# Shifted-patch embedding, causal twelve-head attention and a routed expert layer

A Trainium2 kernel in raw Bass, and a series of changes to it. Each change is traced through the code, then its result is given.

The kernel embeds shifted image patches as 2 × 256 tokens of width 192, runs causal attention over 12 heads in six units of four heads, and adds an expert layer chosen by a router. The Pool, Scalar, Vector and Tensor engines walk the same list `ORDER` and each issues its own part of a stage, so the stages form one schedule spread over the queues. PSUM holds two three-bank `big` buffers and two one-bank `small` buffers; the lists `BIG` and `SMALL`, derived from `ORDER`, give each use its buffer and its index there. The Tensor engine waits in `big_ready` and `ready` for the `read_by` count of the buffer's previous use, and readers wait for `big_full`, `small_full` or a finer count such as `qk_full`. Activations and weights are split into high and low parts such as `xs`, `halves` and `w1_hi`/`w1_lo`, with semaphores ordering the Scalar, Vector and Pool engines that write them.

## The inputs

The reference program's inputs, by name, type and shape:

~~~text
x: float32 [2, 3, 64, 64]
L0_tok_ln_gamma: float32 [144]
L0_tok_ln_beta: float32 [144]
L0_tok_W: float32 [144, 192]
L0_tok_b: float32 [192]
L0_attn_W_attn: float32 [192, 576]
L0_attn_b_attn: float32 [576]
L0_attn_W_proj: float32 [192, 192]
L0_attn_b_proj: float32 [192]
L0_ffn_router_w: float32 [192, 4]
L0_ffn_router_b: float32 [4]
L0_ffn_w1: float32 [4, 192, 192]
L0_ffn_b1: float32 [4, 192]
L0_ffn_w2: float32 [4, 192, 192]
L0_ffn_b2: float32 [4, 192]
~~~

## The kernel

This version passes the check below. Parts that the changes do not touch are left out, as marked.

~~~python
import concourse.bass as bass
from concourse import mybir
from contextlib import ExitStack
def vit_tower(nc, x, tok_gamma, tok_beta, tok_w, tok_b, w_attn, b_attn, w_proj, b_proj,
              router_w, router_b, w1, b1, w2, b2, out):
    fp32 = mybir.dt.float32
    fp32r = mybir.dt.float32r
    bf16 = mybir.dt.bfloat16
    ALU = mybir.AluOpType
    ACT = mybir.ActivationFunctionType
    AX = mybir.AxisListType
    P = 128
    B, C, IMG, _ = x.shape
    PATCH = 4
    SHIFT = PATCH // 2
    G = IMG // PATCH
    ROWS = C * PATCH
    KINDS = 3
    FK = ROWS * PATCH
    F = KINDS * FK
    FB = F - P
    D = tok_w.shape[1]
    DB = D - P
    S = G * G
    TPB = S // P
    NT = B * TPB
    TOK = B * S
    H = 12
    HS = D // H
    HG = 4
    NG = H // HG
    UNITS = B * NG
    PAIRS = H // 2
    SLOT = 4 * HS
    NE, HID = router_w.shape[1], w1.shape[2]
    NH = NE * HID
    HC = NH // P
    TOK_EPS = 1e-5
    EPS = 1e-5
    SCALE = float(HS) ** -0.5
    MASKED = -1e30
    START = (36,)
    FILL = {"tok_t": (0, 2, 0, 0), "tok": (0, 13, 0, 0), "x2_t": (0, 2)}
    STEADY = {("max_t", 0): (("pv", 0), 4),
              ("qkv", 3): (("pv", 0), 4)}
    OFF = float(2 ** 30)
    ctx = ExitStack()
    with ctx:
        def sb(name, shape, dt=fp32):
            return ctx.enter_context(nc.sbuf_tensor(name, shape, dt))
        def sem(name):
            return ctx.enter_context(nc.semaphore(name))
# ... lines 53 to 109 left out
        recip = sb("recip", [P, 2, P])
        ctx_t = sb("ctx_t", [P, B, NG, P])
        best = sb("best", [P, NT])
        tie = sb("tie", [P, NT, NE])
        onehot = sb("onehot", [P, NT, NE])
        onehot_t = sb("onehot_t", [NE, TOK], fp32r)
        others_t = sb("others_t", [NE + 2, TOK], fp32r)
        hidden = sb("hidden", [P, B, HC, S])
        skip = sb("skip", [P, NT, D])
        result = sb("result", [P, NT, D])
        big = [ctx.enter_context(nc.psum_tensor(f"big{i}", [P, 3 * 512], fp32)) for i in range(2)]
        small = [ctx.enter_context(nc.psum_tensor(f"small{i}", [P, 512], fp32)) for i in range(2)]
        ORDER = []
        ORDER += [(stage, int(n)) for stage, n in (use.split() for use in (
            "tok_t 0, tok_t 1, tok 0, tok 1, split 0, x2_t 0, x2_t 1, tok_t 2, tok_t 3, qkv 0, qkv 1, low 0, tok 2, tok 3, v 0, low 1,"
            "v 1, xn 1, turn 0, turn 1, split 1,"
            "scores 0, x2_t 2, x2_t 3, qkv 2, low 2, v 2, max_t 0, scores 1, expo 0, qkv 3, low 3, v 3, max_t 1, turn 2, scores 2, turn 3, pv 0, max_t 2, expo 1, weights 0,"
            "scores 3, expo 2, weights 1, pv 1, max_t 3, scores 4, expo 3, weights 2, pv 2, max_t 4, scores 5, expo 4,"
            "proj 0, max_t 5, norm 0, split 2, pv 3, expo 5, pv 4, x3_t 0, pv 5, route 0, hidden 0, proj 1, more 0,"
            "onehot_t 0, more 1, mask 0, mask 1, mask 2, norm 1, split 3, y 0, x3_t 1, y 1, route 1, hidden 1, onehot_t 1,"
            "more 2, mask 3, mask 4, more 3, mask 5, y 2, y 3").split(","))]
        BIG = [use for use in ORDER if use[0] in ("qkv", "turn", "scores", "expo", "x3_t", "hidden")]
        def small_bank(use):
            if use[0] in ("tok_t", "tok", "x2_t", "y"):
                return use[1] % 2
            return int(use[0] == "pv" and use[1] not in (NG, UNITS - 1) or
                       use in (("max_t", UNITS - 1), ("route", 0), ("onehot_t", 0)))
        SMALL = [[use for use in ORDER if use not in BIG and use[0] not in ("v", "low", "xn", "split", "weights", "norm", "more", "mask") and small_bank(use) == w]
                 for w in range(2)]
        def big_use(what):
            n = BIG.index(what)
            return n % 2, n // 2
        def small_use(what):
            w = 0 if what in SMALL[0] else 1
            return w, SMALL[w].index(what)
        img_in, up_in, zero_in = sem("img_in"), sem("up_in"), sem("zero_in")
        first_in = sem("first_in")
        pad_done = sem("pad_done")
        patches_done = sem("patches_done")
        tokens_in = [sem(f"tokens_in{t}") for t in range(NT)]
        tokw_in, qkvw_in, projw_in, rw_in = sem("tokw_in"), sem("qkvw_in"), sem("projw_in"), sem("rw_in")
        projb_in, h_biased = sem("projb_in"), sem("h_biased")
        w1_in, w2_in = sem("w1_in"), sem("w2_in")
        gb_in = sem("gb_in")
        consts = sem("consts")
# ... lines 155 to 193 left out
        def cols(t):
            return slice(P * t, P * t + P)
        def regroup(queue, t):
            i0 = B * (G // TPB) * (t % TPB) + t // TPB
            queue.dma_start(tokens[:, t, :],
                            patches[i0:i0 + B * (G // TPB) - 1:B, :, :]).then_inc(tokens_in[t], 16)
        def load_chunks(queue, dst, rows, done, blocks=1):
            for c, p0, r0, r1 in ((0, 0, 0, P), (1, 0, P, D), (1, DB, 0, DB), (2, 0, DB, D)):
                d = dst[p0:p0 + r1 - r0, c, :]
                if blocks > 1:
                    d = d.rearrange("d (e n) -> d e n", e=blocks)
                queue.dma_start(d, rows(slice(r0, r1))).then_inc(done, 16)
        @block.sync
        def _(sp):
# ... lines 208 to 221 left out
            for i in range(2):
                sp.dma_start(qkv_bias[i:i + 1, :].bitcast(fp32), bias_parts[:, i, 0:NB1].bitcast(fp32)).then_inc(bias_rows, 16)
                sp.dma_start(r_bias[i:i + 1, :].bitcast(fp32), bias_parts[0:NE, i, NB1 + NB2:].bitcast(fp32)).then_inc(bias_rows, 16)
            sp.dma_start(projb[:], b_proj.rearrange("(a n) -> a n", a=1).to_broadcast([P, D])).then_inc(projb_in, 16)
            load_chunks(sp, rw, lambda r: router_w[r], rw_in)
            w1_v = w1.rearrange("e d n -> d e n")
            load_chunks(sp, w1_sb, lambda r: w1_v[r], w1_in, NE)
            sp.dma_start(w2_sb[:], w2.rearrange("e n d -> (e n) d").rearrange("(c p) d -> p c d", p=P))\
                .then_inc(w2_in, 16)
            sp.dma_start(b2_sb[:], b2).then_inc(w2_in, 16)
            sp.wait_ge(proj_zero, 1)
            heads = w_proj.rearrange("(g j d) n -> j d g n", g=NG, j=HG)
            for j in range(HG):
                for i in range(TPB):
                    p0 = HS * (TPB * j + i)
                    sp.dma_start(projw[p0:p0 + HS, :, i, :], heads[j]).then_inc(projw_in, 16)
            sp.wait_ge(hid_set, 1)
            for i in range(2):
# ... lines 240 to 246 left out
        def _(pool):
            step = [0]
            def link(ins):
                step[0] += 1
                ins.then_inc(pool_step, 1)
                pool.wait_ge(pool_step, step[0])
            link(nc.gpsimd.memset(ident[:], 0.0))
            link(nc.gpsimd.affine_select(out=ident[:], in_=ident[:], compare_op=ALU.not_equal, fill=1.0,
                                         base=0, pattern=[[-1, P]], channel_multiplier=1))
            nc.gpsimd.tensor_copy(ident_b[:], ident[:]).then_inc(idents, 1)
            link(nc.gpsimd.memset(minus_half[:], -0.5))
            link(nc.gpsimd.memset(later[:], 0.0))
            nc.gpsimd.affine_select(out=later[:], in_=later[:], compare_op=ALU.is_ge, fill=MASKED,
                                    base=0, pattern=[[-1, P]], channel_multiplier=1).then_inc(consts, 1)
            link(nc.gpsimd.memset(ones[:], 0.0))
            nc.gpsimd.memset(ones[:, 1, :], 1.0).then_inc(consts, 1)
            nc.gpsimd.memset(bias_in[:], 0.0).then_inc(bias_zero, 1)
            pool.wait_ge(bias_zero, 1)
            with nc.allow_non_contiguous_dma(reason="small vectors"):
                pool.dma_start(bias_in[:, 0:NB1], b_attn.rearrange("(p c) -> p c", c=NB1)).then_inc(bias_loaded, 16)
                pool.dma_start(bias_in[:, NB1:NB1 + NB2],
                               b1.rearrange("e n -> (e n)").rearrange("(p c) -> p c", c=NB2)).then_inc(bias_loaded, 16)
                pool.dma_start(bias_in[0:NE, NB1 + NB2:], router_b.rearrange("(p c) -> p c", c=1))\
                    .then_inc(bias_loaded, 16)
            pool.wait_ge(patches_done, 4)
            regroup(pool, 3)
            n_rstd = [0]
            def rstds(b):
                n_rstd[0] += 1
                pool.wait_ge(var_done, n_rstd[0])
                s = slice(TPB * b, TPB * b + TPB)
                nc.gpsimd.tensor_tensor(rstd[:, s], var_eps[:, s], minus_half[:], ALU.pow).then_inc(rstd_done, 1)
            def causal(u):
                pool.wait_ge(exp_done, u + 1)
                on = probs[:, u % 2, 0:HG * S].rearrange("p (g q) -> p g q", g=HG)[:, :, 0:P]
                off = probs[:, u % 2, HG * S:].rearrange("p (g q) -> p g q", g=HG)
                for blk in (on, off):
                    nc.gpsimd.affine_select(out=blk, in_=blk, compare_op=ALU.is_ge, fill=0.0, base=0,
                                            pattern=[[0, HG], [1, P]], channel_multiplier=-1)\
                        .then_inc(causal_done, 1)
            def skips(b):
                pool.wait_ge(xn_done, 2 * NT + TPB * b + TPB)
                s = slice(TPB * b, TPB * b + TPB)
                nc.gpsimd.tensor_tensor(skip[:, s, :], h[:, s, :], xn[:, s, 0:D], ALU.add)\
                    .then_inc(skip_done, 1)
            def low_halves(lo, w, hi, c):
                return nc.gpsimd.tensor_tensor(lo[:, c, :], w[:, c, :], hi[:, c, :].bitcast(fp32), ALU.subtract)
            rstds(0)
            rstds(1)
            plain = halves[:].bitcast(fp32)
            nc.gpsimd.memset(plain[:, :, 0:H, 0, :], 0.0).then_inc(slots_set, 1)
            nc.gpsimd.memset(plain[:, :, H:2 * H, 0, 2:HS], 0.0).then_inc(slots_set, 1)
            nc.gpsimd.memset(plain[:, :, H:2 * H, 0, 0:2], 1.0).then_inc(slots_set, 1)
            for stage, n in ORDER:
                if stage == "expo":
                    causal(n)
                if stage == "tok" and n % TPB == TPB - 1:
                    rstds(n // TPB)
                    if n > TPB:
                        nc.gpsimd.memset(projw[:], 0.0).then_inc(proj_zero, 1)
                    if n < TPB:
                        pool.wait_ge(qkvw_hi_done, 1)
                        low_halves(qkvw_lo, qkvw, qkvw_hi, 0).then_inc(qkvw_lo_done, 1)
                if stage == "qkv" and n == 0:
                    nc.gpsimd.memset(max_parts[:].bitcast(fp32), 0.0).then_inc(consts, 1)
                    link(nc.gpsimd.memset(expert_rows[:], 0.0))
                    ev = expert_rows[:].rearrange("e (f n) -> e f n", f=NE)
                    nc.gpsimd.affine_select(out=ev, in_=ev, compare_op=ALU.not_equal, fill=OFF, base=0,
                                            pattern=[[-1, NE], [0, HID]], channel_multiplier=1).then_inc(consts, 1)
                    for e in range(NE):
                        link(nc.gpsimd.memset(first_wins[:, :, e:e + 1], float(NE - e)))
                if (stage, n) == ("weights", 0):
                    pool.wait_ge(projb_in, 16)
                    for b in range(B):
                        pool.wait_ge(xn_done, NT + TPB * b + TPB)
                        s = slice(TPB * b, TPB * b + TPB)
                        nc.gpsimd.tensor_tensor(h[:, s, :], h[:, s, :], projb[:].unsqueeze(1).to_broadcast([P, TPB, D]),
                                                ALU.add).then_inc(h_biased, 1)
                    pool.wait_ge(weights_hi, 2)
                    for c in range(2):
                        low_halves(rw_lo, rw, rw_hi, c).then_inc(weights_lo, 1)
                    nc.gpsimd.tensor_tensor(b2_lo[:], b2_sb[:], b2_hi[:].bitcast(fp32), ALU.subtract)\
                        .then_inc(weights_lo, 1)
                if stage == "weights" and n < 2:
                    pool.wait_ge(weights_hi, 3 + n)
                    low_halves(w1_lo, w1_sb, w1_hi, n).then_inc(weights_lo, 1)
                if stage == "proj":
                    rstds(n)
                    skips(n)
        @block.scalar
        def _(act):
            def affine_in(n, vec):
                planes = vec.rearrange("(q c a) -> c q a", c=F // 16, a=1)
                with nc.allow_non_contiguous_dma(reason="a small vector"):
                    act.dma_start(gb_a[:, n:n + 1], planes[0:P // 16]).then_inc(gb_in, 16)
                    act.dma_start(gb_b[0:FB, n:n + 1], planes[P // 16:]).then_inc(gb_in, 16)
            for b in range(B):
                rows = x[b, :, SHIFT:IMG - SHIFT, :].rearrange("c (i r) w -> i c (r w)", r=PATCH)
                act.dma_start(img_up[B + b:B * G:B, :, :].rearrange("i (c r) w -> i c (r w)", c=C),
                              rows).then_inc(up_in, 16)
            affine_in(0, tok_gamma)
            act.wait_ge(patches_done, 4)
            regroup(act, 1)
            affine_in(1, tok_beta)
            act.wait_ge(warm_set, 1)
            nc.scalar.activation(first_act[:], warm[:, 0:1], ACT.Identity)
            def small_in(what):
                w, n = small_use(what)
                act.wait_ge(small_full[w], n + 1)
                return w
            def tok_turned(t):
                w = small_in(("tok_t", t))
                nc.scalar.activation(ft_a[:, cols(t)], small[w][:, 0:P], ACT.Identity, bias=gb_a[:, 1:2],
                                     scale=gb_a[:, 0:1]).then_inc(ft_done, 1)
            def turned_copy(t):
                w = small_in(("x2_t", t))
                nc.scalar.activation(xt[:, :, cols(t)], small[w][:, 0:3 * P].rearrange("p (c q) -> p c q", c=3),
                                     ACT.Copy).then_inc(x2t_done, 1)
            def x_high(n):
                for t in range(TPB * (n % B), TPB * (n % B) + TPB):
                    act.wait_ge(xn_done, NT * (1 + n // B) + t + 1)
                    nc.scalar.activation(xs[:, t, 0, :], xn[:, t, :], ACT.Copy).then_inc(xhi_done, 1)
            def split_high(t):
                a, n = big_use(("qkv", t))
                act.wait_ge(qk_full, t + 1)
                if t >= 2:
                    a2, n2 = big_use(("turn", t - 2))
                    act.wait_ge(big_full[a2], n2 + 1)
                q = big[a][:, 0:D].rearrange("p (n d) -> p n d", n=H)
                k = big[a][:, D:2 * D].rearrange("p (n d) -> p n d", n=H)
                nc.scalar.activation(halves[:, t % 2, 0:H, 1:3, :], q.unsqueeze(2).to_broadcast([P, H, 2, HS]),
                                     ACT.Copy).then_inc(hi_done, 1)
                nc.scalar.activation(halves[:, t % 2, H:2 * H, 1:4:2, :],
                                     k.unsqueeze(2).to_broadcast([P, H, 2, HS]), ACT.Copy).then_inc(hi_done, 1)
            def values_in(t):
                a, n = big_use(("qkv", t))
                act.wait_ge(big_full[a], n + 1)
                v = big[a][:, 512:512 + D].rearrange("p (n d) -> p n d", n=H)
                nc.scalar.activation(v_aug[:, t, 1:2 * H:2, :], v, ACT.Copy).then_inc(v_done, 1)
            def turned_halves(t):
                a, m = big_use(("turn", t))
                for g in (0, 2):
                    if g == 0:
                        act.wait_ge(turn_full, 2 * t + 1)
                    else:
                        act.wait_ge(big_full[a], m + 1)
                    nc.scalar.activation(qk_t[:, g, :, cols(t)],
                                         big[a][:, 512 * g:512 * g + 512].rearrange("p (n q) -> p n q", n=4),
                                         ACT.Copy).then_inc(turned[g], 1)
            def max_rows(u):
                w = small_in(("max_t", u))
                b, g = u // NG, u % NG
                for r0 in (0, SLOT):
                    nc.scalar.activation(qk_t[r0:r0 + 2, g, 0:2, S * b:S * b + S],
                                         small[w][r0:r0 + 2, :].rearrange("p (n q) -> p n q", n=2),
                                         ACT.Copy).then_inc(maxt_done, 1)
            def exps(u):
                a, n = big_use(("expo", u))
                act.wait_ge(big_full[a], n + 1)
                if u >= 2:
                    w, m = small_use(("pv", u - 2))
                    act.wait_ge(small_full[w], m + 1)
                nc.scalar.activation(probs[:, u % 2, :], big[a][:, :], ACT.Exp, scale=SCALE).then_inc(exp_done, 1)
            def gelu(n):
                b, c = n // (HC // 2), n % (HC // 2) * 2
                a, _ = big_use(("hidden", b))
                act.wait_ge(hidden_full, n + 1)
                nc.scalar.activation(hidden[:, b, c:c + 2, :],
                                     big[a][:, S * c:S * (c + 2)].rearrange("p (c q) -> p c q", c=2),
                                     ACT.Gelu).then_inc(hidden_done, 1)
            def qkvw_high(c):
                nc.scalar.activation(qkvw_hi[:, c, :], qkvw[:, c, :], ACT.Copy).then_inc(qkvw_hi_done, 1)
            act.wait_ge(gb_in, 16 * 4)
            act.wait_ge(ones_set, 2)
            for stage, n in ORDER:
                if stage == "tok_t":
                    tok_turned(n)
                if (stage, n) == ("tok_t", 1):
                    act.wait_ge(qkvw_in, 16 * 4)
                    qkvw_high(0)
                    qkvw_high(1)
                if stage == "weights":
                    if n == 0:
                        act.wait_ge(rw_in, 16 * 4)
                        nc.scalar.activation(rw_hi[:], rw[:], ACT.Copy).then_inc(weights_hi, 1)
                        act.wait_ge(w2_in, 16 * 2)
                        nc.scalar.activation(b2_hi[:], b2_sb[:], ACT.Copy).then_inc(weights_hi, 1)
                        act.wait_ge(w1_in, 16 * 4)
                    nc.scalar.activation(w1_hi[:, n, :], w1_sb[:, n, :], ACT.Copy).then_inc(weights_hi, 1)
                if stage == "split":
                    x_high(n)
                if (stage, n) == ("split", 0):
                    qkvw_high(2)
                if stage == "tok" and n >= TPB:
                    w = small_in(("tok", n))
                    act.wait_ge(stats_done, NT + n + 1)
                    nc.scalar.activation(h[:, n, :], small[w][:, 0:D], ACT.Copy).then_inc(h_in, 1)
                if stage == "x2_t":
                    turned_copy(n)
                if stage == "qkv":
                    split_high(n)
                if stage == "v":
                    values_in(n)
                if stage == "turn":
                    turned_halves(n)
                if stage == "max_t":
                    max_rows(n)
                if stage == "expo":
                    exps(n)
                if stage == "x3_t":
                    a, m = big_use(("x3_t", n))
                    act.wait_ge(big_full[a], m + 1)
                    for i in range(TPB):
                        nc.scalar.activation(xt[:, :, cols(TPB * n + i)],
                                             big[a][:, 512 * i:512 * i + 3 * P].rearrange("p (c q) -> p c q", c=3),
                                             ACT.Copy).then_inc(x3t_done, 1)
                if stage == "mask":
                    gelu(n)
        @block.vector
        def _(dve):
            step = [0]
            def link(ins):
                step[0] += 1
                ins.then_inc(dve_step, 1)
                dve.wait_ge(dve_step, step[0])
            def small_in(what):
                w, n = small_use(what)
                dve.wait_ge(small_full[w], n + 1)
                return w
            def big_in(what):
                a, n = big_use(what)
                dve.wait_ge(big_full[a], n + 1)
                return a
# ... lines 480 to 485 left out
            def patch_view(k, j0=0):
                return patches[:, j0:G, FK * k:FK * k + FK].rearrange("p j (r c) -> p j r c", c=PATCH)
# ... lines 488 to 502 left out
            def variances(b, eps):
                ts = range(TPB * b, TPB * b + TPB)
                stats_of[0] += TPB
                dve.wait_ge(stats_done, stats_of[0])
                for t in ts:
                    nc.vector.bn_aggr(mv[:, t, :], stats[:, t, :]).then_inc(aggr_done, 1)
                dve.wait_ge(aggr_done, stats_of[0])
                nc.vector.tensor_scalar(var_eps[:, ts[0]:ts[-1] + 1], mv[:, ts[0]:ts[-1] + 1, 1], eps, None,
                                        ALU.add).then_inc(var_done, 1)
            def normalise(src, b, width):
                n_rstd[0] += 1
                dve.wait_ge(rstd_done, n_rstd[0])
                for t in range(TPB * b, TPB * b + TPB):
                    nc.vector.tensor_scalar(xn[:, t, 0:width], src[:, t, :], mv[:, t, 0:1], rstd[:, t:t + 1],
                                            ALU.subtract, ALU.mult).then_inc(xn_done, 1)
            def split_low(t):
                a, _ = big_use(("qkv", t))
                dve.wait_ge(hi_done, 2 * t + 2)
                q = big[a][:, 0:D].rearrange("p (n d) -> p n d", n=H)
                k = big[a][:, D:2 * D].rearrange("p (n d) -> p n d", n=H)
                for x_, rows, hi, lo in ((q, slice(0, H), 1, 3), (k, slice(H, 2 * H), 1, 2)):
                    nc.vector.tensor_tensor(halves[:, t % 2, rows, lo, :], x_, halves[:, t % 2, rows, hi, :].bitcast(fp32),
                                            ALU.subtract).then_inc(lo_done, 1)
            def turned_halves(t):
                a, _ = big_use(("turn", t))
                dve.wait_ge(turn_full, 2 * t + 2)
                nc.vector.tensor_copy(qk_t[:, 1, :, cols(t)],
                                      big[a][:, 512:2 * 512].rearrange("p (n q) -> p n q", n=4)).then_inc(turned[1], 1)
            def maxima(u):
                a = big_in(("scores", u))
                if u >= 2:
                    w, n = small_use(("max_t", u - 2))
                    dve.wait_ge(small_full[w], n + 1)
                p = u % 2
                nc.vector.tensor_reduce(neg_max[:, p, 0, :],
                                        big[a][:, 2 * 512:3 * 512].rearrange("p (g k) -> p g k", g=HG),
                                        AX.X, ALU.max, negate=True).then_inc(max_done, 1)
                nc.vector.tensor_reduce(neg_max[:, p, 1, :],
                                        big[a][:, 0:2 * 512].rearrange("p (g k) -> p g k", g=HG),
                                        AX.X, ALU.max, negate=True).then_inc(max_done, 1)
                dve.wait_ge(max_done, 2 * u + 2)
                whole = neg_max[:, p, :, :].rearrange("p i (o n) -> p i o n", o=2)
                high, low = (max_parts[:, p, :, :, :, c].rearrange("p i n o -> p i o n") for c in range(2))
                link(nc.vector.tensor_copy(high, whole))
                nc.vector.tensor_tensor(low, whole, high.bitcast(fp32), ALU.subtract).then_inc(max_split, 1)
            def context(u):
                w = small_in(("pv", u))
                nc.vector.reciprocal(recip[:, u % 2, :], small[w][:, P:2 * P]).then_inc(recip_done, 1)
                dve.wait_ge(recip_done, u + 1)
                nc.vector.tensor_tensor(ctx_t[:, u // NG, u % NG, :], small[w][:, 0:P], recip[:, u % 2, :],
                                        ALU.mult).then_inc(pv_out, 1)
            def attention_out(b):
                w = small_in(("proj", b))
                dve.wait_ge(h_biased, b + 1)
                s = slice(TPB * b, TPB * b + TPB)
                nc.vector.tensor_tensor(h[:, s, :], small[w][:, 0:TPB * D].rearrange("p (t d) -> p t d", t=TPB),
                                        h[:, s, :], ALU.add).then_inc(h_out, 1)
                dve.wait_ge(h_out, b + 1)
                for t in (TPB * b, TPB * b + 1):
                    nc.vector.bn_stats(stats[:, t, :], h[:, t, :]).then_inc(stats_done, 1)
            def route(b):
                w = small_in(("route", b))
                s = slice(TPB * b, TPB * b + TPB)
# ... lines 566 to 574 left out
            def onehot_rows(b):
                w = small_in(("onehot_t", b))
                s = slice(S * b, S * b + S)
                dve.wait_ge(others_set, 1)
                nc.vector.tensor_scalar(others_t[0:NE, s], small[w][0:NE, 0:S], 1.0, None,
                                        ALU.subtract).then_inc(onehott_done, 1)
                nc.vector.tensor_copy(onehot_t[:, s], small[w][0:NE, 0:S]).then_inc(onehott_done, 1)
            def last_sum(t):
                w = small_in(("y", t))
                dve.wait_ge(skip_done, t // TPB + 1)
                nc.vector.tensor_tensor(result[:, t, :], small[w][:, 0:D], skip[:, t, :],
                                        ALU.add).then_inc(result_done, 1)
# ... lines 587 to 593 left out
            def tok_turned(t):
                dve.wait_ge(gb_in, 16 * 4)
                dve.wait_ge(ones_set, 1)
                dve.wait_ge(ftb_full, t + 1)
                nc.vector.tensor_scalar(ft_b[0:FB, cols(t)], big[1][0:FB, 512 * (t % 2):512 * (t % 2) + P],
                                        gb_b[:, 0:1], gb_b[:, 1:2], ALU.mult, ALU.add).then_inc(ftb_done, 1)
# ... lines 600 to 606 left out
            for stage, n in ORDER:
# ... lines 608 to 620 left out
                if stage == "xn":
                    dve.wait_ge(h_in, TPB * (n + 1))
                    normalise(h, n, D)
                if stage == "proj":
                    variances(n, EPS)
                if stage == "tok_t":
                    tok_turned(n)
                if (stage, n) == ("tok_t", 1):
                    normalise(tokens, 1, F)
                if stage == "norm":
                    normalise(h, n, D)
                if stage == "split":
                    for t in range(TPB * (n % B), TPB * (n % B) + TPB):
                        dve.wait_ge(xhi_done, NT * (n // B) + t + 1)
                        nc.vector.tensor_tensor(xs[:, t, 1, :], xn[:, t, :], xs[:, t, 0, :].bitcast(fp32),
                                                ALU.subtract).then_inc(xlo_done, 1)
                    if n == 0:
                        dve.wait_ge(qkvw_hi_done, 2)
                        nc.vector.tensor_tensor(qkvw_lo[:, 1, :], qkvw[:, 1, :], qkvw_hi[:, 1, :].bitcast(fp32),
                                                ALU.subtract).then_inc(qkvw_lo_rest, 1)
                if (stage, n) == ("expo", UNITS - 1):
                    nc.vector.memset(others_t[:].bitcast(fp32), 1.0).then_inc(others_set, 1)
                    dve.wait_ge(consts, 4)
                    nc.vector.tensor_copy(hid_rows[:], expert_rows[:]).then_inc(hid_set, 1)
                if stage == "low":
                    split_low(n)
                if stage == "turn":
                    turned_halves(n)
                if stage == "scores":
                    if n == 0:
                        dve.wait_ge(consts, 4)
                    maxima(n)
                if stage == "pv":
                    context(n)
                if stage == "route":
                    route(n)
                if stage == "onehot_t":
                    onehot_rows(n)
                if stage == "y":
                    last_sum(n)
        @block.tensor
        def _(pe):
            def read_by(what):
                stage, n = what
                return {
                    "tok_t": (ft_done, n + 1), "tok": (h_in, n + 1), "x2_t": (x2t_done, n + 1),
                    "qkv": (lo_done, 2 * n + 2), "turn": (turned[0], n + 1),
                    "scores": (max_done, 2 * n + 2), "max_t": (maxt_done, 2 * n + 2),
                    "expo": (exp_done, n + 1), "pv": (pv_out, n + 1),
                    "proj": (h_out, n + 1),
                    "x3_t": (x3t_done, 2 * n + 2), "route": (logit_in, n + 1),
                    "onehot_t": (onehott_done, 2 * n + 2), "hidden": (hidden_done, HC // 2 * (n + 1)),
                    "y": (result_done, n + 1),
                }[stage]
            def ready(what):
                w, n = small_use(what)
                if n:
                    pe.wait_ge(*read_by(SMALL[w][n - 1]))
                return w
            def big_ready(what):
                a, n = big_use(what)
                if n:
                    last = BIG[2 * (n - 1) + a]
                    pe.wait_ge(*read_by(last))
                    if last[0] == "qkv":
                        pe.wait_ge(v_done, last[1] + 1)
                    if last[0] == "turn":
                        pe.wait_ge(turned[1], last[1] + 1)
                        pe.wait_ge(turned[2], last[1] + 1)
                return a
            def mm(o, l, r, start=True, stop=True, **k):
                return nc.tensor.matmul(o, l, r, start=start, stop=stop, **k)
            def turn_tokens(t):
                w = ready(("tok_t", t))
                nc.tensor.transpose(small[w][:, 0:P], xn[:, t, 0:P], ident[:]).then_inc(small_full[w], 1)
                if t >= 2:
                    pe.wait_ge(ftb_done, t - 1)
                nc.tensor.transpose(big[1][0:FB, 512 * (t % 2):512 * (t % 2) + P], xn[:, t, P:F], ident[:])\
                    .then_inc(ftb_full, 1)
            def turn_rows(o, t):
                rows = xs[:, t, :, :].rearrange("p s d -> p (s d)")
                for c in range(3):
                    last = nc.tensor.transpose(o[:, P * c:P * c + P].bitcast(fp32r), rows[:, P * c:P * c + P],
                                               ident_r[:])
                return last
            def products(c0, c1, w_hi, w_lo):
                return [(k, w[:, k, c0:c1]) for k, w in ((0, w_hi), (1, w_hi), (2, w_hi), (0, w_lo), (1, w_lo))]
            def rows_out(what, xa, xb, wa, wb, width):
                w = ready(what)
                t = what[1]
                mm(small[w][:, 0:width], xa[:, cols(t)], wa, stop=False)
                mm(small[w][:, 0:width], xb[:, cols(t)], wb, start=False).then_inc(small_full[w], 1)
            def qkv(t, o, c0, c1):
                a, _ = big_use(("qkv", t))
                mm(big[a][:, o:o + c1 - c0], ones_r[:], qkv_bias[:, c0:c1], stop=False)
                for n, (k, w) in enumerate(products(c0, c1, qkvw_hi, qkvw_lo)):
                    if t == 0 and n == 3:
                        pe.wait_ge(qkvw_lo_done, 1)
                        pe.wait_ge(qkvw_lo_rest, 1)
                    last = mm(big[a][:, o:o + c1 - c0], xt[:, k, cols(t)], w, start=False, stop=(n == 4))
                return last
            def turn_halves(t):
                a = big_ready(("turn", t))
                pe.wait_ge(lo_done, 2 * t + 2)
                pe.wait_ge(hi_done, 2 * t + 2)
                pe.wait_ge(slots_set, 3)
                for g in range(NG):
                    for i in range(4):
                        n = PAIRS * (i // 2) + 2 * g + i % 2
                        last = nc.tensor.transpose(
                            big[a][:, 512 * g + P * i:512 * g + P * i + P].bitcast(fp32r),
                            halves[:, t % 2, 2 * n:2 * n + 2, :, :].rearrange("p n s d -> p (n s d)"), ident_r[:])
                    if g < NG - 1:
                        last.then_inc(turn_full, 1)
                last.then_inc(big_full[a], 1)
            def qk(hd, which, b, c0, c1):
                r = SLOT * (hd % 2)
                return qk_t[r:r + SLOT, hd // HG, 2 * which + hd % HG // 2, S * b + c0:S * b + c1]
            def scores(u):
                a = big_ready(("scores", u))
                b, g = u // NG, u % NG
                areas = [(big[a][:, 0:512].rearrange("p (g k) -> p g k", g=2), S, P),
                         (big[a][:, 512:1024].rearrange("p (g k) -> p g k", g=2), S, P),
# ... lines 744 to 758 left out
            def max_rows(u):
                w = ready(("max_t", u))
                pe.wait_ge(max_split, u + 1)
                for i in range(TPB):
                    for n in range(2):
                        c = S * n + P * i
                        last = nc.tensor.transpose(
                            small[w][0:SLOT + 2, c:c + P].bitcast(fp32r),
                            max_parts[:, u % 2, i, n, :, :].rearrange("p o s -> p (o s)")[:, 0:SLOT + 2], ident_r[:])
                last.then_inc(small_full[w], 1)
            def shifted_scores(u):
                a = big_ready(("expo", u))
                b, g = u // NG, u % NG
                pe.wait_ge(maxt_done, 2 * u + 2)
                def place(j, k0):
                    c = (512 * (j % 2) + S * (j // 2)) if k0 == 0 else 1024 + P * (2 * (j % 2) + j // 2)
                    return big[a][:, c:c + S - k0]
# ... lines 776 to 800 left out
            def project(b):
                w = ready(("proj", b))
                pe.wait_ge(pv_out, NG * (b + 1))
                for g in range(NG):
                    last = mm(small[w][:, 0:TPB * D], ctx_t[:, b, g, :],
                              projw[:, g, :, :].rearrange("p i n -> p (i n)"), start=(g == 0), stop=(g == NG - 1))
                last.then_inc(small_full[w], 1)
            def hidden_in(b, chunks):
                a, _ = big_use(("hidden", b))
                s = slice(S * b, S * b + S)
                for c in chunks:
                    o = big[a][:, S * c:S * c + S]
                    for n, (k, w) in enumerate(products(P * c, P * c + P, w1_hi, w1_lo)):
                        mm(o, w, xt[:, k, s], start=(c % 2 == 0 and n == 0), skip_group_check=True)
            def mask_experts(n):
                b, c0 = n // (HC // 2), n % (HC // 2) * 2
                a, _ = big_use(("hidden", b))
                pe.wait_ge(onehott_done, 2 * b + 1)
                s = slice(S * b, S * b + S)
                for c in (c0, c0 + 1):
                    last = mm(big[a][:, S * c:S * c + S], hid_rows[:, P * c:P * c + P], others_t[:, s],
                              start=False, skip_group_check=True)
                last.then_inc(hidden_full, 1)
# ... lines 824 to 835 left out
            def keep_warm(n):
                for i in range(n):
                    mm(big[1][:, 1024:1536], warm[:, 0:P], warm[:])
# ... lines 839 to 842 left out
            for stage, n in ORDER:
# ... lines 844 to 864 left out
                if stage == "qkv":
# ... lines 866 to 870 left out
                    pe.wait_ge(x2t_done, n + 1)
                    qkv(n, 0, 0, 2 * D).then_inc(qk_full, 1)
                if stage == "v":
                    a, _ = big_use(("qkv", n))
                    qkv(n, 512, 2 * D, 3 * D).then_inc(big_full[a], 1)
                if stage == "turn":
                    turn_halves(n)
                if stage == "scores":
                    pe.wait_ge(consts, 4)
                    pe.wait_ge(ones_set, 3)
                    scores(n)
# ... lines 882 to 895 left out
                if stage == "route":
                    w = ready(("route", n))
                    pe.wait_ge(weights_lo, 2)
                    pe.wait_ge(x3t_done, 2 * n + 2)
                    for i in range(TPB):
                        o = small[w][:, NE * i:NE * i + NE]
                        mm(o, ones_r[:], r_bias[:], stop=False)
                        for j, (k, rws) in enumerate(products(0, NE, rw_hi, rw_lo)):
                            last = mm(o, xt[:, k, cols(TPB * n + i)], rws, start=False, stop=(j == 4))
                    last.then_inc(small_full[w], 1)
                if stage == "onehot_t":
                    w = ready(("onehot_t", n))
                    pe.wait_ge(onehot_done, n + 1)
                    for i in range(TPB):
                        last = nc.tensor.transpose(small[w][0:NE, P * i:P * i + P], onehot[:, TPB * n + i, :],
                                                   ident[:])
                    last.then_inc(small_full[w], 1)
                if stage == "hidden":
                    pe.wait_ge(weights_hi, 5)
                    pe.wait_ge(weights_lo, 5)
                    big_ready(("hidden", n))
                    pe.wait_ge(x3t_done, 2 * n + 2)
                    hidden_in(n, (0, 1))
                if stage == "more":
                    c = 2 + 2 * (n % 2)
                    hidden_in(n // 2, (c, c + 1))
                if stage == "mask":
                    pe.wait_ge(hid_b1, 16 * 2)
                    mask_experts(n)
                if stage == "y":
                    pe.wait_ge(w2_in, 16 * 2)
                    pe.wait_ge(weights_lo, 5)
                    experts_out(n)
_INS = ['x', 'L0_tok_ln_gamma', 'L0_tok_ln_beta', 'L0_tok_W', 'L0_tok_b', 'L0_attn_W_attn', 'L0_attn_b_attn',
        'L0_attn_W_proj', 'L0_attn_b_proj', 'L0_ffn_router_w', 'L0_ffn_router_b', 'L0_ffn_w1', 'L0_ffn_b1',
        'L0_ffn_w2', 'L0_ffn_b2']
def kernel(**inputs):
# ... lines 933 to 938 left out
    for name in _INS:
        a = _np.ascontiguousarray(inputs[name])
        arrays[f"in_{name}_dram"] = a
        args.append(nc.dram_tensor(f"in_{name}_dram", a.shape, _mybir.dt.from_np(a.dtype), kind="ExternalInput").ap())
    out = nc.dram_tensor("out_dram", (2, 256, 192), _mybir.dt.float32, kind="ExternalOutput").ap()
# ... lines 944 to 947 left out
~~~

## The check

Each version is built for the chip and then run in the instruction-level simulator with its race detector on. The run must end, and the outputs must be finite and agree with the reference within bounds. A version can fail by a data race (a PSUM bank conflict among them), a semaphore race, a deadlock, NaN or inf, wrong values, a read of memory that it has not written, or a refusal by the build. The simulator fills memory that was never written with NaN and refuses most reads of bytes that still belong to an earlier tile.

## Change 1, to the kernel above

~~~diff
--- before.py
+++ after.py
@@ -638,7 +638,7 @@
                         dve.wait_ge(qkvw_hi_done, 2)
                         nc.vector.tensor_tensor(qkvw_lo[:, 1, :], qkvw[:, 1, :], qkvw_hi[:, 1, :].bitcast(fp32),
                                                 ALU.subtract).then_inc(qkvw_lo_rest, 1)
-                if (stage, n) == ("expo", UNITS - 1):
+                if (stage, n) == ("turn", 3):
                     nc.vector.memset(others_t[:].bitcast(fp32), 1.0).then_inc(others_set, 1)
                     dve.wait_ge(consts, 4)
                     nc.vector.tensor_copy(hid_rows[:], expert_rows[:]).then_inc(hid_set, 1)
@@ -911,8 +911,7 @@
                                                    ident[:])
                     last.then_inc(small_full[w], 1)
                 if stage == "hidden":
-                    pe.wait_ge(weights_hi, 5)
-                    pe.wait_ge(weights_lo, 5)
+                    pe.wait_ge(weights_lo, 4)
                     big_ready(("hidden", n))
                     pe.wait_ge(x3t_done, 2 * n + 2)
                     hidden_in(n, (0, 1))
~~~

The change moves the Vector engine's fill of `others_t` and copy into `hid_rows` from the last `expo` to `turn 3`, and replaces the Tensor engine's two waits before `hidden_in` with `weights_lo` at 4. Two things are to be checked: whether every chunk of `w1_hi` and `w1_lo` is complete before `hidden_in` reads it, and whether `expert_rows` is complete before the earlier copy into `hid_rows`.

The Pool raises `weights_lo` for `rw_lo` twice, `b2_lo`, then `w1_lo` chunks 0 and 1, so 4 covers chunk 0 only. Chunk 1 is written at `weights 1`, ahead of the Pool's fifth `rstds` call at `proj 0`. In the Trainium skill, "GPSIMD Engine Reference", a core starts an instruction only after its share of the previous one, so `rstd_done` at 5 covers chunk 1. The fifth `normalise` waits for that 5 and yields `xn_done` 9 and 10, which `x_high(2)` awaits at `split 2`. The Scalar queue is a strict FIFO (the Trainium skill, "PSUM — Partial Sum Buffer"); `split 2` and all `w1_hi` copies precede `x3_t 0` there. `pe.wait_ge(x3t_done, 2 * n + 2)` therefore covers every chunk.

The Pool raises `consts` for `later`, `ones`, `max_parts` and `expert_rows`, in that order. `dve.wait_ge(consts, 4)` still stands directly before the copy, so `expert_rows` is filled. The Vector engine already awaits 4 at `scores 0`, ahead of `turn 3`, so the move adds no new dependence.

Verdict: it passes the check.

Result: the version passed the check.

## Change 2, on top of change 1

~~~diff
--- before.py
+++ after.py
@@ -123,17 +123,16 @@
         ORDER += [(stage, int(n)) for stage, n in (use.split() for use in (
             "tok_t 0, tok_t 1, tok 0, tok 1, split 0, x2_t 0, x2_t 1, tok_t 2, tok_t 3, qkv 0, qkv 1, low 0, tok 2, tok 3, v 0, low 1,"
             "v 1, xn 1, turn 0, turn 1, split 1,"
-            "scores 0, x2_t 2, x2_t 3, qkv 2, low 2, v 2, max_t 0, scores 1, expo 0, qkv 3, low 3, v 3, max_t 1, turn 2, scores 2, turn 3, pv 0, max_t 2, expo 1, weights 0,"
-            "scores 3, expo 2, weights 1, pv 1, max_t 3, scores 4, expo 3, weights 2, pv 2, max_t 4, scores 5, expo 4,"
-            "proj 0, max_t 5, norm 0, split 2, pv 3, expo 5, pv 4, x3_t 0, pv 5, route 0, hidden 0, proj 1, more 0,"
+            "scores 0, x2_t 2, x2_t 3, qkv 2, low 2, v 2, max_t 0, weights 0, scores 1, expo 0, qkv 3, low 3, v 3, max_t 1, turn 2, scores 2, turn 3, pv 0, max_t 2, expo 1,"
+            "scores 3, expo 2, pv 1, max_t 3, scores 4, expo 3, pv 2, max_t 4, scores 5, expo 4,"
+            "proj 0, pv 3, max_t 5, norm 0, split 2, expo 5, pv 4, x3_t 0, pv 5, route 0, hidden 0, proj 1, more 0,"
             "onehot_t 0, more 1, mask 0, mask 1, mask 2, norm 1, split 3, y 0, x3_t 1, y 1, route 1, hidden 1, onehot_t 1,"
             "more 2, mask 3, mask 4, more 3, mask 5, y 2, y 3").split(","))]
         BIG = [use for use in ORDER if use[0] in ("qkv", "turn", "scores", "expo", "x3_t", "hidden")]
         def small_bank(use):
             if use[0] in ("tok_t", "tok", "x2_t", "y"):
                 return use[1] % 2
-            return int(use[0] == "pv" and use[1] not in (NG, UNITS - 1) or
-                       use in (("max_t", UNITS - 1), ("route", 0), ("onehot_t", 0)))
+            return int(use[0] == "pv" and use[1] < UNITS - 1 or use in (("route", 0), ("onehot_t", 0)))
         SMALL = [[use for use in ORDER if use not in BIG and use[0] not in ("v", "low", "xn", "split", "weights", "norm", "more", "mask") and small_bank(use) == w]
                  for w in range(2)]
         def big_use(what):
@@ -315,21 +314,19 @@
                                             pattern=[[-1, NE], [0, HID]], channel_multiplier=1).then_inc(consts, 1)
                     for e in range(NE):
                         link(nc.gpsimd.memset(first_wins[:, :, e:e + 1], float(NE - e)))
-                if (stage, n) == ("weights", 0):
+                if stage == "weights":
                     pool.wait_ge(projb_in, 16)
                     for b in range(B):
                         pool.wait_ge(xn_done, NT + TPB * b + TPB)
                         s = slice(TPB * b, TPB * b + TPB)
                         nc.gpsimd.tensor_tensor(h[:, s, :], h[:, s, :], projb[:].unsqueeze(1).to_broadcast([P, TPB, D]),
                                                 ALU.add).then_inc(h_biased, 1)
-                    pool.wait_ge(weights_hi, 2)
-                    for c in range(2):
-                        low_halves(rw_lo, rw, rw_hi, c).then_inc(weights_lo, 1)
+                    pool.wait_ge(weights_hi, 5)
+                    for lo, w, hi in ((rw_lo, rw, rw_hi), (w1_lo, w1_sb, w1_hi)):
+                        for c in range(2):
+                            low_halves(lo, w, hi, c).then_inc(weights_lo, 1)
                     nc.gpsimd.tensor_tensor(b2_lo[:], b2_sb[:], b2_hi[:].bitcast(fp32), ALU.subtract)\
                         .then_inc(weights_lo, 1)
-                if stage == "weights" and n < 2:
-                    pool.wait_ge(weights_hi, 3 + n)
-                    low_halves(w1_lo, w1_sb, w1_hi, n).then_inc(weights_lo, 1)
                 if stage == "proj":
                     rstds(n)
                     skips(n)
@@ -426,13 +423,13 @@
                     qkvw_high(0)
                     qkvw_high(1)
                 if stage == "weights":
-                    if n == 0:
-                        act.wait_ge(rw_in, 16 * 4)
-                        nc.scalar.activation(rw_hi[:], rw[:], ACT.Copy).then_inc(weights_hi, 1)
-                        act.wait_ge(w2_in, 16 * 2)
-                        nc.scalar.activation(b2_hi[:], b2_sb[:], ACT.Copy).then_inc(weights_hi, 1)
-                        act.wait_ge(w1_in, 16 * 4)
-                    nc.scalar.activation(w1_hi[:, n, :], w1_sb[:, n, :], ACT.Copy).then_inc(weights_hi, 1)
+                    act.wait_ge(rw_in, 16 * 4)
+                    nc.scalar.activation(rw_hi[:], rw[:], ACT.Copy).then_inc(weights_hi, 1)
+                    act.wait_ge(w2_in, 16 * 2)
+                    nc.scalar.activation(b2_hi[:], b2_sb[:], ACT.Copy).then_inc(weights_hi, 1)
+                    act.wait_ge(w1_in, 16 * 4)
+                    for c in range(3):
+                        nc.scalar.activation(w1_hi[:, c, :], w1_sb[:, c, :], ACT.Copy).then_inc(weights_hi, 1)
                 if stage == "split":
                     x_high(n)
                 if (stage, n) == ("split", 0):
~~~

The change gathers the weight splitting into one earlier `weights` stage, moves `pv 3` ahead of `max_t 5`, and reassigns `small` banks. Two things are to be checked: whether every use in the reordered `SMALL` lists is issued only after its bank's previous use has been read, and whether the Pool's wait for `weights_hi` at 5, now ahead of `causal(0)`, is met without a cycle among the queues.

Both `SMALL` lists are rebuilt from the new `ORDER`. From `max_t 0` on, bank 0 holds `max_t 0` to `max_t 4`, `proj 0`, `max_t 5`, `pv 5`, `proj 1`, `y 0`, `route 1`, `onehot_t 1`, `y 2`; bank 1 holds `pv 0` to `pv 4`, `route 0`, `onehot_t 0`, `y 1`, `y 3`. `ready` waits for the preceding entry: `proj 0` for `maxt_done` 10, `max_t 5` for `h_out` 1, `pv 5` for `maxt_done` 12, `proj 1` for `pv_out` 6, `route 0` for `pv_out` 5. Each count marks that use's last read, so no bank is overwritten early.

The Scalar engine's single `weights` stage raises `weights_hi` five times: `rw_hi`, `b2_hi` and three chunks of `w1_hi`. Its loads are issued before `sp.wait_ge(proj_zero, 1)`. To get there it passes `max_rows(0)`, fed by `maxima(0)` and the Tensor engine's `max_t 0`. Those need `slots_set` 3 and `consts` 4, which the Pool raised earlier in its queue. `causal(0)` serves `pv 0`, after `weights 0` in `ORDER`, so no circle closes.

Verdict: it passes the check.

Result: the version passed the check.

## Change 3, to the kernel above

~~~diff
--- before.py
+++ after.py
@@ -426,13 +426,13 @@
                     qkvw_high(0)
                     qkvw_high(1)
                 if stage == "weights":
-                    if n == 0:
-                        act.wait_ge(rw_in, 16 * 4)
-                        nc.scalar.activation(rw_hi[:], rw[:], ACT.Copy).then_inc(weights_hi, 1)
-                        act.wait_ge(w2_in, 16 * 2)
-                        nc.scalar.activation(b2_hi[:], b2_sb[:], ACT.Copy).then_inc(weights_hi, 1)
-                        act.wait_ge(w1_in, 16 * 4)
-                    nc.scalar.activation(w1_hi[:, n, :], w1_sb[:, n, :], ACT.Copy).then_inc(weights_hi, 1)
+                    act.wait_ge(rw_in, 16 * 4)
+                    nc.scalar.activation(rw_hi[:], rw[:], ACT.Copy).then_inc(weights_hi, 1)
+                    act.wait_ge(w2_in, 16 * 2)
+                    nc.scalar.activation(b2_hi[:], b2_sb[:], ACT.Copy).then_inc(weights_hi, 1)
+                    act.wait_ge(w1_in, 16 * 4)
+                    for c in range(3):
+                        nc.scalar.activation(w1_hi[:, c, :], w1_sb[:, c, :], ACT.Copy).then_inc(weights_hi, 1)
                 if stage == "split":
                     x_high(n)
                 if (stage, n) == ("split", 0):
~~~

The change makes the Scalar engine write `rw_hi`, `b2_hi` and all three chunks of `w1_hi` at each `weights` stage. Two things are to be checked: whether every write of these buffers is ordered against the reads by the Pool's `low_halves` and the Tensor engine, and whether each `weights_hi` count the Pool waits for still implies that the chunk it reads is written.

`ORDER` holds `weights 0`, 1 and 2, and the Scalar block now runs whole at each, so `rw_hi` is written three times. The Pool reads it at `weights 0`, after `pool.wait_ge(weights_hi, 2)`. Between the first and second write the Scalar queue passes `expo 2`, where `exps` awaits `big_full` for that use and `small_full` for `pv 0`. The Pool's increments after its reads are `weights_lo`, `causal_done` from unit 2, and `rstd_done` and `skip_done` from `proj 0`. Those first serve `route`, `pv 2`, `norm 0` and `y`, all later than `weights 1`. `act.wait_ge(rw_in, 16 * 4)` was met at `weights 0`. The second write of `rw_hi` is thus unordered against the Pool's read, which is a race. `rw` is unchanged, so the rewrite stores equal values; the check's ordering rule is what breaks.

The first stage raises `weights_hi` for `rw_hi`, `b2_hi` and chunks 0, 1, 2, so the Pool's waits at 2, 3 and 4 still name written data. `w1_hi` is rewritten likewise, but `rw_hi` comes first in each stage.

Verdict: it fails with a data race.

Result: the version failed with a data race.

~~~text
RaceCondition: Single-core race (core 0)
WRITE(rw_hi) without proper synchronization with prior op READ(rw_hi) which is Pool instruction #41, but this WRITE is only synchronized with Pool instructions through #36.
Prior Instruction I-168 :  PL TensorTensor wait:S[weights_hi]>=2 out=[dt.float32r@rw_lo_set:[[8, 128], [1, 4]]] in=[dt.float32@rw_set:[[12, 128], [1, 4]], dt.float32@rw_hi_set:[[12, 128], [1, 4]]] op=AluOpType.subtract  update:S[weights_lo]++1
Current Instruction I-306 : ACT Activation wait:S[rw_in]>=64 out=[dt.float32r@rw_hi_set:[[12, 128], [1, 12]]] in=[dt.float32@rw_set:[[12, 128], [1, 12]], 0, 1, 0] func=ActivationFunctionType.Copy  update:S[weights_hi]++1
~~~
